# A change to a kernel

A Trainium2 kernel in raw Bass. Each change is traced through the code before it is run; then its result is given, and at the end why.

## The inputs

The reference program's inputs, by name, type and shape:

~~~text
x: float32 [4, 1024, 256]
ctx_1024: float32 [4, 77, 256]
mask_BxSxS2_bk1: bool [4, 1024, 77]
L0_attn_Wq: float32 [256, 256]
L0_attn_bq: float32 [256]
L0_attn_Wk: float32 [256, 256]
L0_attn_bk: float32 [256]
L0_attn_Wv: float32 [256, 256]
L0_attn_bv: float32 [256]
L0_attn_Wo: float32 [256, 256]
L0_attn_bo: float32 [256]
L0_attn_W_cross: float32 [16, 16, 16]
L0_attn_shift_weights: float32 [16, 8]
L0_attn_gate: float32 [16]
L0_xattn_Wq: float32 [256, 256]
L0_xattn_Wk: float32 [256, 256]
L0_xattn_Wv: float32 [256, 256]
L0_xattn_Wo: float32 [256, 256]
L0_ffn_w_gate: int32 [768, 256]
L0_ffn_w_up: int32 [768, 256]
L0_ffn_w_down: int32 [256, 768]
~~~

## The kernel

This version passes the check below. Parts that the changes do not touch are left out, as marked.

~~~python
from contextlib import ExitStack
import concourse.bass as bass
from concourse import mybir
F32 = mybir.dt.float32
F32R = mybir.dt.float32r
BF16 = mybir.dt.bfloat16
I32 = mybir.dt.int32
U8 = mybir.dt.uint8
ALU = mybir.AluOpType
ACT = mybir.ActivationFunctionType
AX = mybir.AxisListType.X
P = 128
NEG = -1.0e30
EPS = 1e-5
HG = 4
# ... lines 16 to 18 left out
def need(eng, semaphore, count):
    if count > 0:
        eng.wait_ge(semaphore, count)
def program(nc, x, ctx_t, mask_t, Wq, bq, Wk_t, bk, Wv_t, bv, Wo_t, bo, W_cross, shift_w, gate,
            xWq, xWk, xWv, xWo, gate_t, up_t, down_t, out):
    B, S, D = x.shape
    S2 = ctx_t.shape[2]
    H, HD = W_cross.shape[0], W_cross.shape[1]
    MS = shift_w.shape[1]
    HID = gate_t.shape[1]
    KT = D // P
    HT = HID // P
    CH = 512
    J = CH // P
    G = B * H // HG
    GB = H // HG
    HP = P // HD
    SK = 80
# ... lines 37 to 39 left out
    VW = 2 * HD
    VC = HD + 1
    NKT = S // P
    NB = 3
    SCALE = float(HD) ** -0.5
    WSCALE = 1.0 / 127.0
    NCH = B * S // CH
    DT = S * H // P
    assert (D, HD, S, S2 <= SK, HG * VW, NCH) == (256, 16, 1024, True, P, 2 * B)
    def dram(name, shape, dt):
        return nc.dram_tensor(name, shape, dt, kind="Internal").ap()
    qk3 = dram("qk3", (2, B, KT, 3, P, S), BF16)
    vs = dram("vs", (G, P, NKT, VC * HG), F32)
# ... lines 53 to 60 stand in the diff
    with root:
        side = ["left"]
        def sb(scope, name, shape, dt=F32):
            return scope.enter_context(nc.sbuf_tensor(name, shape, dt, side=side[0]))
        def sem(name):
            return root.enter_context(nc.semaphore(name))
        def sems(name, n):
            return [sem(f"{name}{i}") for i in range(n)]
        bank = [root.enter_context(nc.psum_tensor(f"bank{i}", [P, 512], F32)) for i in range(8)]
# ... lines 70 to 77 left out
        tri_q = sb(root, "tri_q", [P, HG, P], BF16)
        tri_k = sb(root, "tri_k", [P, HG, P], BF16)
        negid = sb(root, "negid", [MR, HG, SK], BF16)
        sel = sb(root, "sel", [3 * H, KT, P], BF16)
        mhalf = sb(root, "mhalf", [P, J])
        ones = sb(root, "ones", [P, 512], BF16)
        minus = sb(root, "minus", [2, 512], BF16)
        xres = sb(root, "xres", [P, NCH, J, D])
        wo = sb(root, "wo", [P, KT, D])
# ... lines 87 to 93 stand in the diff
                nc.vector.bn_stats(stat[:, j], src[:, j]).then_inc(s_sum, 1)
            v.wait_ge(s_sum, NSUM * c + J)
            even, odd = stat[:, :, 1], stat[:, :, 4]
            nc.vector.tensor_tensor(mom[:, 1], even, odd, ALU.add).then_inc(s_sum, 1)
            nc.vector.tensor_tensor(mom[:, 2], even, odd, ALU.subtract).then_inc(s_sum, 1)
            nc.vector.tensor_tensor(mom[:, 3], stat[:, :, 2], stat[:, :, 5], ALU.add).then_inc(s_sum, 1)
            v.wait_ge(s_sum, NSUM * c + J + 3)
            nc.vector.tensor_scalar(mom[:, 0], mom[:, 1], 0.5 * sign, None, ALU.mult).then_inc(s_sum, 1)
            nc.vector.scalar_tensor_tensor(mom[:, 4], mom[:, 2], 0.25, mom[:, 2], ALU.mult, ALU.mult).then_inc(s_sum, 1)
            nc.vector.tensor_scalar(mom[:, 5], mom[:, 3], 1.0 / D, EPS, ALU.mult, ALU.add).then_inc(s_sum, 1)
            v.wait_ge(s_sum, NSUM * c + J + 6)
            nc.vector.tensor_tensor(ve, mom[:, 4], mom[:, 5], ALU.add).then_inc(s_sum, 1)
        def cut_products(dst, terms):
            n = 0
            for a, b in terms:
                for i, j in ((0, 0), (0, 1), (1, 0)):
                    mm = nc.tensor.matmul(dst, a[:, i], b[:, j], start=(n == 0), stop=(n == 3 * len(terms) - 1))
# ... lines 111 to 156 left out
        s_con = sem("a_con")
# ... lines 158 to 190 left out
        def qkv_sync(sp):
# ... lines 192 to 234 left out
            for u in range(2):
                sp.wait_ge(so[u], 64 * B)
                sp.wait_ge(vo[u], 16 * B)
            sp.wait_ge(ko, 16 * KT)
            sp.wait_ge(s_later, 16 * 4)
        def qkv_gpsimd(g):
# ... lines 241 to 245 left out
            nc.gpsimd.affine_select(out=blk[:], in_=blk[:], compare_op=ALU.is_ge, fill=0.0,
                                    base=0, pattern=[[-HD, HP], [0, HD]], channel_multiplier=1).then_inc(s_g, 1)
# ... lines 248 to 252 left out
            nc.gpsimd.affine_select(out=blk[:], in_=blk[:], compare_op=ALU.is_ge, fill=0.0,
                                    base=HD - 1, pattern=[[HD, HP], [0, HD]], channel_multiplier=-1).then_inc(s_g, 1)
            g.wait_ge(s_g, 8)
            def weight_low(raw, w, which):
                g.wait_ge(s_wh, which + 1)
                nc.gpsimd.tensor_tensor(w[:, 1], raw[:], w[:, 0].bitcast(F32), ALU.subtract).then_inc(s_kl, 1)
            nc.gpsimd.memset(trif[:], 0.0).then_inc(s_con, 1)
            nc.gpsimd.memset(self_[:], 0.0).then_inc(s_con, 1)
# ... lines 261 to 267 stand in the diff
                                    base=0, pattern=[[1, P]], channel_multiplier=-1).then_inc(s_con, 1)
            for part in range(3):
                nc.gpsimd.affine_select(out=self_[:], in_=self_[:], compare_op=ALU.not_equal, fill=1.0,
                                        base=-H * part, pattern=[[-HP, KT], [-1, HP], [0, HD]],
                                        channel_multiplier=1).then_inc(s_con, 1)
                g.wait_ge(s_con, 8 + part)
            power1(g, 0)
            weight_low(n_k, wk, 0)
            weight_low(n_v, wv, 1)
            for h in range(HG):
                nc.gpsimd.tensor_copy(tri_q[:, h, :], trif[:, 0, :]).then_inc(s_con, 1)
                nc.gpsimd.tensor_copy(tri_k[:, h, :], trif[:, 1, :]).then_inc(s_con, 1)
                nc.gpsimd.tensor_scalar(negid[:, h, :], ident[0:MR, 0:SK], NEG, None, ALU.mult).then_inc(s_con, 1)
            nc.gpsimd.tensor_copy(identb[:], ident[:]).then_inc(s_con, 1)
            nc.gpsimd.tensor_copy(sel[:], self_[:]).then_inc(s_con, 1)
            g.wait_ge(s_con, 10 + 3 * HG + 2)
            g.wait_ge(s_kl, 2)
            def low(c, n):
                g.wait_ge(s_m, 4 * c + n + 1)
                nc.gpsimd.tensor_tensor(parts[:, c % 2, n, part_at(n, 2)], rest[:, n], parts[:, c % 2, n, part_at(n, 1)],
                                        ALU.subtract).then_inc(s_lo, 1)
# ... lines 289 to 538 left out
        NST = len(st_units)
# ... lines 540 to 542 left out
        ring = [("m", i) for i in range(len(mx_units))]
        ring.insert(n_half + 4, ("t", 0))
        ring.append(("t", 1))
        NMX = len(ring)
        NPS, LAG, LATE = 16, 3, 3
        MXB, STB, PVB = (0, 1, 2), (3, 4, 5), (6, 7)
        NMB, NSB = len(MXB), len(STB)
        plan, at = [], 0
        for u in range(NST):
# ... lines 552 to 556 left out
            upto = max(0, u - LATE + 1) * (NMX - 1) // (NST - LATE)
            plan += [("r", n, 1) for n in range(at, upto)]
            at = upto
# ... lines 560 to 587 left out
        NOUT = 16 * (HG + 1)
# ... lines 589 to 605 left out
        def self_sync(sp):
            def maxima(g, c):
                sp.wait_ge(s_mxe, g * NMX + ring.index(("t", c)) + 1)
                sp.dma_start(stq[g % NB][R:RM, c].rearrange("a h q -> a (h q)"),
                             mrow[:, g % 2, c]).then_inc(md[g % 2][c], 16)
            def store(g):
                b, i = g // GB, g % GB
                sp.wait_ge(s_u, 2 * g + 2)
                for h in range(HG):
                    row = HD * (HG * (i % 2) + h)
                    sp.dma_start(oall[row:row + HD, b, i // 2],
                                 u_out[h * VW:h * VW + HD, g % 2]).then_inc(us[g % 2], 16)
                rows = S // DT * HG
                sp.dma_start(den[rows * i:rows * (i + 1), b],
                             u_out[HD:P:VW, g % 2].rearrange("a (c t) -> a c t", t=DT)).then_inc(us[g % 2], 16)
# ... lines 621 to 648 left out
        def self_vector(v, first):
            def item(g, n):
                kind, m = ring[n]
                N = g * NMX + n
                src = bank[MXB[N % NMB]]
                v.wait_ge(s_mxf, N + 1)
                if kind == "t":
                    nc.vector.tensor_copy(mrow[:, g % 2, m], src[0:32, 0:P // 2].bitcast(BF16)).then_inc(s_mxe, 1)
                    return
                half, k, r, h0, hb, _, w, _ = mx_units[m]
                nc.vector.tensor_reduce(pm[:, k, h0:h0 + hb, r],
                                        src[:, 0:hb * w].rearrange("p (h w) -> p h w", h=hb),
                                        AX, ALU.max).then_inc(s_mxe, 1)
                if m == n_half - 1 or m == len(mx_units) - 1:
                    parts_of_max(g, half, N)
# ... lines 664 to 686 left out
        def self_scalar(a):
# ... lines 688 to 696 left out
            for g in range(G):
                for u, (half, kt, h0, hb, q0, n, diag) in enumerate(st_units):
                    U = g * NST + u
# ... lines 700 to 708 left out
        def self_tensor(t, first):
            def maxima(g, n):
                i, N = g % NB, g * NMX + n
                kind, m = ring[n]
                dst = bank[MXB[N % NMB]]
                if n == 0:
                    t.wait_ge(ld[i], 16 * NLD * (g // NB + 1))
                need(t, s_mxe, N + 1 - NMB)
                if kind == "t":
                    t.wait_ge(s_mt, 2 * g + m + 1)
                    nc.tensor.transpose(dst[0:32, 0:P // 2].bitcast(BF16),
                                        mt[:, m].rearrange("p t m -> p (t m)"), identb[:]).then_inc(s_mxf, 1)
                    return
                half, k, r, h0, hb, k0, w, diag = mx_units[m]
                for h in range(hb):
                    mm = nc.tensor.matmul(dst[:, h * w:(h + 1) * w],
                                          stq[i][0:R, half, h0 + h, r * P:(r + 1) * P],
                                          stk[i][0:R, h0 + h, k0:k0 + w],
                                          start=(h == 0), stop=not diag, skip_group_check=True)
                if diag:
                    mm = nc.tensor.matmul(dst[:, 0:hb * w].rearrange("p (h w) -> p h w", h=hb)[:, :, w - P:w],
                                          identb[:], tri_q[:, 0:hb], start=False, stop=True, skip_group_check=True)
                mm.then_inc(s_mxf, 1)
            def scores(g, u):
                i, U = g % NB, g * NST + u
                half, kt, h0, hb, q0, n, diag = st_units[u]
# ... lines 735 to 737 left out
                dst = bank[STB[U % NSB]]
                for h in range(hb):
                    mm = nc.tensor.matmul(dst[:, h * n:(h + 1) * n],
                                          stk[i][0:RM, h0 + h, kt * P:(kt + 1) * P], stq[i][0:RM, half, h0 + h, q0:q0 + n],
                                          start=(h == 0), stop=not diag, skip_group_check=True)
                if diag:
                    mm = nc.tensor.matmul(dst[:, 0:hb * n].rearrange("p (h n) -> p h n", h=hb)[:, :, 0:P],
                                          identb[:], tri_k[:, 0:hb], start=False, stop=True, skip_group_check=True)
                mm.then_inc(s_st, 1)
            def products(g, s):
                half, kt, first, end, fresh, last, q0, n, hb = sets[s]
# ... lines 749 to 751 left out
                for h in range(HG):
                    mm = nc.tensor.matmul(bank[PVB[half]][h * VW:h * VW + VC, q0:512], va[g % NB][:, kt, :, h],
# ... lines 754 to 797 left out
        OB, QB, BB, EB = (0, 1), (4, 5), (6, 7), 2
        TB2 = (2, 3)
# ... lines 800 to 832 left out
        def project2(t, c):
            t.wait_ge(s_on, KT * (c + 1))
            for w in range(2):
                need(t, s_x1, 2 * (c - 1) + w + 1)
                for i in range(2):
                    for k in range(KT):
                        mm = nc.tensor.matmul(bank[OB[w]][:, i * D:(i + 1) * D],
# ... lines 840 to 842 left out
        def sums2(v, c):
            u = c % 3
            v.wait_ge(s_xb, c + 1)
            for w in range(2):
                v.wait_ge(s_pj, 2 * c + w + 1)
                x_ = xres[:, c, 2 * w:2 * w + 2].rearrange("p j d -> p (j d)")
# ... lines 849 to 961 left out
        def mid_tensor(t):
            def turn(c):
                t.wait_ge(cs_xn, J * (c + 1))
                for k in range(KT):
                    need(t, cs_xt, KT * (c - 1) + k + 1)
                    for j in range(J):
                        mm = nc.tensor.transpose(bank[TB2[k]][:, j * P:(j + 1) * P],
                                                 cxn[:, c % 2, j, k * P:(k + 1) * P], ident[:])
                    mm.then_inc(cs_tr, 1)
            project2(t, 2)
            turn(0)
            t.wait_ge(s_u, 2 * G)
            for k in range(KT):
                spread(t, 3, k)
            for c in range(NCH):
                t.wait_ge(cs_xt, KT * (c + 1))
                for n in range(KT):
                    need(t, cs_r, KT * (c - 1) + n + 1)
                    for k in range(KT):
                        mm = nc.tensor.matmul(bank[QB[n]][:], xwq[:, k, n * P:(n + 1) * P], cxnt[:, c % 2, k],
                                              start=(k == 0), stop=(k == KT - 1))
                    mm.then_inc(cs_q, 1)
                if c + 4 < NCH:
                    for k in range(KT):
                        spread(t, c + 4, k)
                if c + 1 < NCH:
                    turn(c + 1)
                if c + 3 < NCH:
# ... lines 990 to 1009 stand in the diff
        s_mk = sem("d_mk")
        xs_set = sem("d_set")
        xs_mxf = sem("d_mxf")
        xs_mxe = sem("d_mxe")
        xs_cmb = sem("d_cmb")
        xs_mt = sem("d_mt")
        xmd = [sems(f"d_md{i}", 2) for i in range(2)]
# ... lines 1017 to 1019 left out
        xs_u = sem("d_u")
        xus = sems("d_us", 2)
        s_iw = sems("d_iw", 3)
# ... lines 1023 to 1025 left out
        def load_keys(sp):
            sp.wait_ge(s_u, 2 * G)
            for slot, first, number in K_RUNS:
                for o in range(KT):
                    sp.dma_start(xstk[HD * slot:HD * (slot + number), o * HP:(o + 1) * HP]
                                 .rearrange("p h b s -> p h (b s)"),
                                 xk3[o, first:first + number].rearrange("c (r h) s -> (c r) h s", h=HP)).then_inc(s_kx, 16)
            sp.dma_start(mku[0:S2], mask_t).then_inc(s_mu, 16)
        def load_later(sp):
            sp.wait_ge(s_pad, 2)
            sp.dma_start(mk[S2:MR].rearrange("p b s -> p (b s)").rearrange("p (n s) -> p n s", s=512),
                         ones[S2:MR, None, :].to_broadcast([MR - S2, B * S // 512, 512])).then_inc(xs_set, 16)
            sp.dma_start(xstk[R:RM].rearrange("p h b s -> p (h b s)").rearrange("p (n s) -> p n s", s=512),
                         minus[:, None, :].to_broadcast([2, H * B * SK // 512, 512])).then_inc(xs_set, 16)
        def load_weight(sp, n):
            if n == 2:
                sp.wait_ge(s_fl, NPC)
            src = (gate_t, up_t, down_t)[n]
            sp.dma_start(iw[:, n % 2].rearrange("p (t n) -> p t n", n=src.shape[1]),
                         src.rearrange("(t p) n -> p t n", p=P)).then_inc(s_iw[n], 16)
# ... lines 1046 to 1054 left out
        def ffn_weight_low(g, x):
# ... lines 1056 to 1058 left out
            nc.gpsimd.tensor_tensor(piece(w[:, 1], j), iw[:, n % 2, j * PW:(j + 1) * PW].bitcast(F32),
                                    piece(w[:, 0], j).bitcast(F32), ALU.subtract).then_inc(s_fl, 1)
        def masks(a):
            a.wait_ge(s_mu, 16)
            nc.scalar.activation(mk[0:S2], mku[0:S2], ACT.Identity).then_inc(s_mk, 1)
        def load_cross(sp, g):
            b, i = g // GB, g % GB
            for slot, first, number in Q_RUNS:
                for c in range(2):
                    sp.dma_start(xstq[i][HD * slot:HD * (slot + number), c],
                                 xq3[b, i // 2, first:first + number, :, c * 512:(c + 1) * 512]
                                 .rearrange("c (r h) s -> (c r) h s", h=HP)
# ... lines 1071 to 1154 stand in the diff
            for g in range(G):
                for u in range(NST2):
                    U = g * NST2 + u
                    a.wait_ge(xs_st, U + 1)
                    need(a, xs_pv, U + 1 - NPS2)
                    nc.scalar.activation(xprob[:, U % NPS2], bank[STB[U % NSB]][0:SK, :], ACT.Exp).then_inc(xs_ex, 1)
                    if u == NST2 - 1:
                        outputs(g, 0)
                    if g and u == LAG2:
                        outputs(g - 1, 1)
                    if u == NST2 - 2 and 1 <= g <= 3 * NPC:
# ... lines 1166 to 1178 stand in the diff
                                        xmt[:, m].rearrange("p t m -> p (t m)"), identb[:]).then_inc(xs_mxf, 1)
                    return
                for h in range(HG):
                    nc.tensor.matmul(dst[:, h * SK:(h + 1) * SK], xstq[i][0:R, m // 4, h, m % 4 * P:(m % 4 + 1) * P],
                                     xstk[0:R, i * HG + h, b], start=(h == 0), stop=False, skip_group_check=True)
                nc.tensor.matmul(dst[:, 0:HG * SK], mk[:, b, m * P:(m + 1) * P], negid[:].rearrange("k h l -> k (h l)"),
                                 start=False, stop=True, skip_group_check=True).then_inc(xs_mxf, 1)
            def scores(g, u):
                i, b, U = g % GB, g // GB, g * NST2 + u
                half, h = u // HG, u % HG
                if h == 0:
                    t.wait_ge(xmd[g % 2][half], 16 * (g // 2 + 1))
                need(t, xs_ex, U + 1 - NSB)
                dst = bank[STB[U % NSB]]
                q = slice(half * 512, half * 512 + 512)
                at = (i * HG + h) * B * SK + b * SK
                cols = min(P, H * B * SK - at)
                nc.tensor.matmul(dst[0:cols, :], xstk[:].rearrange("p h b s -> p (h b s)")[0:RM, at:at + cols],
                                 xstq[i][0:RM, half, h], start=True, stop=False, skip_group_check=True)
                nc.tensor.matmul(dst[0:cols, :], negid[:].rearrange("k h l -> k (h l)")[:, 0:cols], mk[:, b, q],
                                 start=False, stop=True, skip_group_check=True).then_inc(xs_st, 1)
            def products(g, half):
                i, b = g % GB, g // GB
# ... lines 1202 to 1235 stand in the diff
        es_sum = sem("e_sum")
        es_pow = sem("e_pow")
        es_xn = sem("e_xn_")
        es_tr = sem("e_tr")
        es_xh = sem("e_xh")
        es_xt = sem("e_xt")
        es_gu = sem("e_gu")
        es_sg = sem("e_sg_")
        es_h = sem("e_h")
        es_hh = sem("e_hh")
        es_hl = sem("e_hl")
# ... lines 1247 to 1284 stand in the diff
            v.wait_ge(es_pow, c + 1)
            need(v, es_tr, KT * (c - 1))
# ... lines 1287 to 1310 stand in the diff
                sp.wait_ge(yd[u], 16 * B)
        def ffn_gpsimd(g):
            def hidden_low(c, h):
                g.wait_ge(es_hh, HT * c + h + 1)
                nc.gpsimd.tensor_tensor(ht[:, c % 2, 1, h], hf[:, h % 2], ht[:, c % 2, 0, h].bitcast(F32),
                                        ALU.subtract).then_inc(es_hl, 1)
            hidden_low(0, 0)
            hidden_low(0, 1)
            for c in range(NCH):
                more = c + 1 < NCH
                if more:
                    power3(g, c + 1)
# ... lines 1323 to 1330 stand in the diff
                    hidden_low(c + 1, 1)
        def ffn_vector(v):
            def hidden(c, h):
                if h == 0:
                    need(v, es_y, 2 * (c - 1))
                v.wait_ge(es_sg, HT * c + h + 1)
                need(v, es_hl, HT * c + h - 1)
                nc.vector.tensor_tensor(hf[:, h % 2], bank[5 + 2 * (h % 2)][:], sg[:, h % 2], ALU.mult).then_inc(es_h, 1)
                v.wait_ge(es_h, HT * c + h + 1)
                nc.vector.tensor_copy(ht[:, c % 2, 0, h], hf[:, h % 2]).then_inc(es_hh, 1)
            def turned_low(c):
                for k in range(KT):
# ... lines 1343 to 1360 stand in the diff
                hidden(c, 5)
                if more:
                    hidden(c + 1, 0)
                    hidden(c + 1, 1)
# ... lines 1365 to 1371 stand in the diff
                                            xres[:, c, 2 * w:2 * w + 2].rearrange("p j d -> p (j d)"),
                                            ALU.add).then_inc(es_yo, 1)
        def ffn_scalar(a):
            def turned(c):
                need(a, es_gu, HT * (c - 1))
                for k in range(KT):
                    a.wait_ge(es_tr, KT * c + k + 1)
                    nc.scalar.activation(exnt[:, c % 2, 0, k], bank[TB2[k]][:], ACT.Identity).then_inc(es_xh, 1)
            def silu(c, h):
                a.wait_ge(es_gu, HT * c + h + 1)
# ... lines 1382 to 1386 left out
            for c in range(NCH):
                more = c + 1 < NCH
# ... lines 1389 to 1396 left out
        def ffn_tensor(t):
            def turn(c):
                t.wait_ge(es_xn, J * (c + 1))
                for k in range(KT):
                    need(t, es_xt, KT * (c - 1) + k + 1)
                    for j in range(J):
                        mm = nc.tensor.transpose(bank[TB2[k]][:, j * P:(j + 1) * P],
                                                 exn[:, c % 2, j, k * P:(k + 1) * P], ident[:])
                    mm.then_inc(es_tr, 1)
            def gate_up(c, h):
                if h == 0:
                    t.wait_ge(es_xt, KT * (c + 1))
                need(t, es_h, HT * c + h - 1)
                for w_, o in ((wg, 4), (wu, 5)):
# ... lines 1411 to 1435 stand in the diff
                gate_up(c, HT - 1)
                if more:
                    gate_up(c + 1, 0)
                    gate_up(c + 1, 1)
                down(c)
        qkv.close()
        keep = root.enter_context(ExitStack())
        oall = sb(keep, "oall", [P, B, KT, S])
        rd = sb(keep, "rd", [3 * H, B, S], BF16)
# ... lines 1445 to 1464 left out
        cross = root.enter_context(ExitStack())
        xpm = sb(cross, "xpm", [P, 2, HG, 4])
        xmt = sb(cross, "xmt", [P, 2, 2, HG * 4], BF16)
        xmrow = sb(cross, "xmrow", [2 * HG * 4, 2, 2, P], BF16)
        xstk = sb(cross, "xstk", [P, H, B, SK], BF16)
        mk = sb(cross, "mk", [MR, B, S], BF16)
        xstq = [sb(cross, f"xstq{i}", [P, 2, HG, 512], BF16) for i in range(GB - 1)]
        side[0] = "left"
# ... lines 1473 to 1481 stand in the diff
        erstd = sb(ffn_left, "e_rstd", [P, 2, J])
        exn = sb(ffn_left, "e_xn", [P, 2, J, D])
        wg = sb(ffn_left, "wg", [P, 2, KT, HID], F32R)
        wu = sb(ffn_left, "wu", [P, 2, KT, HID], F32R)
# ... lines 1486 to 1493 stand in the diff
        last = root.enter_context(ExitStack())
        yo = sb(last, "e_yo", [P, 2, J, D])
        exnt = sb(last, "e_xnt", [P, 2, 2, KT, CH], F32R)
        sg = sb(last, "e_sg", [P, 2, CH])
        hf = sb(last, "e_hf", [P, 2, CH])
        ht = sb(last, "e_ht", [P, 2, 2, HT, CH], F32R)
        with nc.Block() as block:
            @block.sync
            def _(sp):
# ... lines 1503 to 1513 left out
            def _(g):
# ... lines 1515 to 1523 left out
            def _(v):
# ... lines 1525 to 1537 left out
            def _(a):
# ... lines 1539 to 1547 left out
            def _(t):
# ... lines 1549 to 1560 left out
def kernel(**inputs):
# ... lines 1562 to 1594 left out
    for name, a in laid:
        a = np.ascontiguousarray(a)
        arrays[name] = a
        args.append(nc.dram_tensor(name, a.shape, mybir.dt.from_np(a.dtype), kind="ExternalInput").ap())
# ... lines 1599 to 1602 left out
~~~

## The check

Each version is built for the chip and then run in the instruction-level simulator with its race detector on. The run must end, and the outputs must be finite and agree with the reference within bounds. A version can fail by a data race, a semaphore race, a deadlock, NaN or inf, wrong values, a read of memory that it has not written, or a refusal by the build. The simulator fills memory that was never written with NaN and refuses most reads of bytes that still belong to an earlier tile. The race detector takes semaphore waits and drains, with what follows from them, as order. Queue order serves between TensorE's matmuls and transposes, except in the row-tile case below; on another engine it does not order a compute instruction's write after an earlier compute instruction's read, whatever the distance. It also counts as data races, when nothing orders them, two engines on one PSUM bank and 32-partition quadrant, reads included; two matmuls from different row tiles of one tiling mode into one bank and quadrant; and two Pool instructions in which different Q7 cores both read or both write the same 16 partitions, the cores being counted from each operand's start partition. A wait on an engine's compute instruction covers its earlier compute instructions. Most reads of SBUF or PSUM bytes last written under another tensor's name are refused, padding included.

## Change 1, to the kernel above

~~~diff
--- before.py
+++ after.py
@@ -53,8 +53,7 @@
     rd3 = dram("rd3", (B, 3, H, S), BF16)
     xq3 = dram("xq3", (B, KT, 3, P, S), BF16)
     xk3 = dram("xk3", (KT, 3, P, B * SK), BF16)
-    od2 = dram("od2", (G, HG, 2, HD, S), F32)
-    rdn2 = dram("rdn2", (G * HG, S), F32)
+    xrd3 = dram("xrd3", (B, 3, H, S), BF16)
     xv = x.rearrange("b (h j p) d -> (b h) p j d", j=J, p=P)
     ov = out.rearrange("b (h j p) d -> (b h) p j d", j=J, p=P)
     root = ExitStack()
@@ -87,7 +86,7 @@
         xwq = sb(root, "xwq", [P, KT, D])
         xwo = sb(root, "xwo", [P, KT, D])
         bo_b = sb(root, "bo_b", [P, D])
-        vx = sb(root, "vx", [SK, B, H, VW])
+        vx = sb(root, "vx", [SK, B, H, VC])
         NSUM = J + 7
         def moments(v, s_sum, c, src, stat, mom, ve, sign=1.0):
             for j in range(J):
@@ -261,7 +260,7 @@
             nc.gpsimd.memset(vx[:], 0.0).then_inc(s_con, 1)
             nc.gpsimd.memset(kp[:], 0.0).then_inc(s_con, 1)
             g.wait_ge(s_con, 4)
-            nc.gpsimd.memset(vx[0:S2, :, :, HD:VW], 1.0).then_inc(s_con, 1)
+            nc.gpsimd.memset(vx[0:S2, :, :, HD:VC], 1.0).then_inc(s_con, 1)
             nc.gpsimd.affine_select(out=trif[:, 0, :], in_=trif[:, 0, :], compare_op=ALU.is_ge, fill=NEG,
                                     base=0, pattern=[[-1, P]], channel_multiplier=1).then_inc(s_con, 1)
             nc.gpsimd.affine_select(out=trif[:, 1, :], in_=trif[:, 1, :], compare_op=ALU.is_ge, fill=NEG,
@@ -990,20 +989,45 @@
                     project2(t, c + 3)
             t.wait_ge(cs_xt, KT * NCH)
             t.wait_ge(cs_r, KT * NCH)
-        ring2 = [("m", i) for i in range(8)]
-        ring2.insert(6, ("t", 0))
-        ring2.append(("t", 1))
-        NMX2, NST2, NPS2, LAG2, AHEAD, LATE2 = len(ring2), 2 * HG, 8, 3, 2, 2
-        plan2, at = [], 0
+        NST2, NPS2, LAG2, AHEAD, LATE2 = 2 * HG, 8, 3, 2, 2
+        def cross_items(g):
+            todo = [[] for u in range(NST2)]
+            b, i = g // GB - 1, g % GB
+            if b >= 0 and i == 2:
+                todo[4].append(("s", 2 * b, 0))
+                todo[5].append(("s", 2 * b, 1))
+                todo[7].append(("o", 2 * b, 0))
+            if b >= 0 and i == 3:
+                todo[0].append(("o", 2 * b, 1))
+                todo[1].append(("s", 2 * b + 1, 0))
+                todo[2].append(("s", 2 * b + 1, 1))
+                todo[4].append(("o", 2 * b + 1, 0))
+                todo[6].append(("o", 2 * b + 1, 1))
+            if g + AHEAD - 1 < G:
+                todo[LATE2].append(("t", g + AHEAD - 1, 1))
+            if g + AHEAD < G:
+                ring = maxima_of(g + AHEAD)
+                for n, item in enumerate(ring):
+                    todo[LATE2 + n * (NST2 - LATE2) // len(ring)].append(item)
+            return todo
+        def maxima_of(g):
+            return [("m", g, m) for m in range(6)] + [("t", g, 0)] + [("m", g, m) for m in range(6, 8)]
+        lead2 = []
+        for g in range(AHEAD):
+            lead2 += maxima_of(g)
+            if g + 1 < AHEAD:
+                lead2.append(("t", g, 1))
+        steps2 = [cross_items(g) for g in range(G)]
+        order2 = lead2 + [item for step in steps2 for due in step for item in due]
+        place2 = {item: n for n, item in enumerate(order2)}
+        NMX2 = len(order2)
+        N_LATE = NCH - 2
+        plan2 = []
         for u in range(NST2):
             plan2.append(("s", u, 0))
-            if u == LATE2:
-                plan2.append(("r", NMX2 - 1, AHEAD - 1))
             plan2 += [("p", half, -1) for half in range(2) if HG * (half + 1) - 1 == NST2 + u - LAG2]
             plan2 += [("p", half, 0) for half in range(2) if HG * (half + 1) - 1 == u - LAG2]
-            upto = max(0, u + 1 - LATE2) * (NMX2 - 1) // (NST2 - LATE2)
-            plan2 += [("r", n, AHEAD) for n in range(at, upto)]
-            at = upto
+            plan2.append(("r", u, 0))
         xld = sems("d_ld", GB)
         s_kx = sem("d_kx")
         s_mu = sem("d_mu")
@@ -1071,84 +1095,80 @@
                                  [:, HG * (i % 2):HG * (i % 2 + 1)]).then_inc(xld[i], 16)
         def cross_sync(sp, first):
             def maxima(g, c):
-                sp.wait_ge(xs_mxe, g * NMX2 + ring2.index(("t", c)) + 1)
+                sp.wait_ge(xs_mxe, place2["t", g, c] + 1)
                 sp.dma_start(xstq[g % GB][R:RM, c].rearrange("a h q -> a (h q)"),
                              xmrow[:, g % 2, c]).then_inc(xmd[g % 2][c], 16)
-            def store(g):
-                sp.wait_ge(xs_u, 2 * g + 2)
-                sp.dma_start(od2[g:g + 1].rearrange("a h w r t -> (a h w r) t"), xu[:, g % 2]).then_inc(xus[g % 2], 16)
             if first:
                 maxima(0, 0)
                 maxima(0, 1)
                 maxima(1, 0)
                 return
             for g in range(G):
+                b, i = g // GB - 1, g % GB
                 if g + GB - 1 < G:
                     need(sp, xs_st, g * NST2)
                     load_cross(sp, g + GB - 1)
                 if g + 1 < G:
                     maxima(g + 1, 1)
+                if b >= 0 and i == 2:
+                    load_shares3(sp, b)
                 if g:
-                    store(g - 1)
+                    store_sums3(sp, g - 1)
                 if g + AHEAD < G:
                     maxima(g + AHEAD, 0)
-                if g < 2:
-                    load_weight(sp, g)
-                if g == 6:
-                    load_weight(sp, 2)
-                b = g // GB - 1
-                if b >= 0 and g % GB == 1:
-                    for w in range(2):
-                        sp.wait_ge(xus[w], 16 * 2 * (b + 1))
-                    load_den2(sp, b)
-                if b >= 0 and g % GB == 2:
-                    store_inverse(sp, b)
-                if 7 <= g < 7 + 2 * KT:
-                    load_ffn(sp, (g - 7) // KT, [(g - 7) % KT])
-            store(G - 1)
+                if g in (0, 3, 7):
+                    load_weight(sp, (0, 3, 7).index(g))
+                if b >= 0 and i == 1:
+                    store_shares3(sp, b)
+            store_sums3(sp, G - 1)
         def cross_gpsimd(g):
             for x in range(3 * NPC):
                 ffn_weight_low(g, x)
-            for c in range(2):
-                quotients3(g, c)
             power3(g, 0)
         def cross_vector(v, first):
-            def item(g, n):
-                kind, m = ring2[n]
-                N = g * NMX2 + n
+            def item(N):
+                kind, g, m = order2[N]
                 src = bank[MXB[N % NMB]]
                 v.wait_ge(xs_mxf, N + 1)
                 if kind == "t":
                     nc.vector.tensor_copy(xmrow[:, g % 2, m], src[0:32, 0:P // 2].bitcast(BF16)).then_inc(xs_mxe, 1)
-                    return
-                half, r = m // 4, m % 4
-                nc.vector.tensor_reduce(xpm[:, half, :, r], src[:, 0:HG * SK].rearrange("p (h w) -> p h w", h=HG),
-                                        AX, ALU.max).then_inc(xs_mxe, 1)
-                if r == 3:
-                    v.wait_ge(xs_mxe, N + 1)
-                    top = xpm[:, half].rearrange("p h r -> p (h r)")
-                    nc.vector.tensor_copy(xmt[:, half, 0], top).then_inc(xs_cmb, 1)
-                    v.wait_ge(xs_cmb, 2 * g + half + 1)
-                    nc.vector.tensor_tensor(xmt[:, half, 1], top, xmt[:, half, 0], ALU.subtract).then_inc(xs_mt, 1)
+                elif kind == "s":
+                    o = sums_of(g, m)
+                    nc.vector.tensor_tensor(o, src[:], o, ALU.mult).then_inc(xs_mxe, 1)
+                elif kind == "o":
+                    x_ = xres[:, g, 2 * m:2 * m + 2].rearrange("p j d -> p (j d)")
+                    nc.vector.tensor_tensor(x_, src[:], x_, ALU.add).then_inc(xs_mxe, 1)
+                else:
+                    half, r = m // 4, m % 4
+                    nc.vector.tensor_reduce(xpm[:, half, :, r], src[:, 0:HG * SK].rearrange("p (h w) -> p h w", h=HG),
+                                            AX, ALU.max).then_inc(xs_mxe, 1)
+                    if r == 3:
+                        v.wait_ge(xs_mxe, N + 1)
+                        top = xpm[:, half].rearrange("p h r -> p (h r)")
+                        nc.vector.tensor_copy(xmt[:, half, 0], top).then_inc(xs_cmb, 1)
+                        v.wait_ge(xs_cmb, 2 * g + half + 1)
+                        nc.vector.tensor_tensor(xmt[:, half, 1], top, xmt[:, half, 0], ALU.subtract).then_inc(xs_mt, 1)
             if first:
-                for n in range(AHEAD * NMX2 - 1):
-                    item(n // NMX2, n % NMX2)
+                for N in range(len(lead2)):
+                    item(N)
                 return
+            N = len(lead2)
             for g in range(G):
-                if g + 1 < G:
-                    item(g + 1, NMX2 - 1)
-                if g + AHEAD < G:
-                    for n in range(NMX2 - 1):
-                        item(g + AHEAD, n)
-                b = g // GB - 1
-                if b >= 0 and g % GB == 1:
-                    inverse(v, b)
-            sums3(v, 0)
-            normalise3(v, 0)
+                for due in steps2[g]:
+                    for _ in due:
+                        item(N)
+                        N += 1
+                b, i = g // GB - 1, g % GB
+                if b >= 0 and i == 1:
+                    shares3(v, b)
+                if g == G - 3:
+                    moments3(v, 0)
+                if g == G - 2:
+                    normalise3(v, 0)
         def cross_scalar(a):
             def outputs(g, c):
                 if c == 0:
-                    need(a, xus[g % 2], 16 * (g // 2))
+                    need(a, xus[g % 2], NOUT * (g // 2))
                 a.wait_ge(xs_pv, g * NST2 + HG * (c + 1))
                 nc.scalar.activation(xu[:, g % 2, c * 512:(c + 1) * 512], bank[PVB[c]][:],
                                      ACT.Identity).then_inc(xs_u, 1)
@@ -1166,13 +1186,21 @@
                         ffn_weight_high(a, g - 1)
             outputs(G - 1, 1)
         def cross_tensor(t, first):
-            def maxima(g, n):
-                i, b, N = g % GB, g // GB, g * NMX2 + n
-                kind, m = ring2[n]
+            def item(N):
+                kind, g, m = order2[N]
+                i, b = g % GB, g // GB
                 dst = bank[MXB[N % NMB]]
-                if n == 0:
+                if kind == "m" and m == 0:
                     t.wait_ge(xld[i], 32 * len(Q_RUNS) * (b + 1))
                 need(t, xs_mxe, N + 1 - NMB)
+                if kind == "s":
+                    t.wait_ge(s_rl2, 16 * (g // 2 + 1))
+                    nc.tensor.matmul(dst[:], sel[:, m], shares_of(g), start=True, stop=True).then_inc(xs_mxf, 1)
+                    return
+                if kind == "o":
+                    t.wait_ge(xs_mxe, place2["s", g, KT - 1] + 1)
+                    project3(dst, g, m).then_inc(xs_mxf, 1)
+                    return
                 if kind == "t":
                     t.wait_ge(xs_mt, 2 * g + m + 1)
                     nc.tensor.transpose(dst[0:32, 0:P // 2].bitcast(BF16),
@@ -1202,34 +1230,34 @@
                 need(t, xs_u, 2 * g + half - 1)
                 t.wait_ge(xs_ex, g * NST2 + HG * (half + 1))
                 for h in range(HG):
-                    mm = nc.tensor.matmul(bank[PVB[half]][h * VW:(h + 1) * VW, :], vx[:, b, i * HG + h],
+                    mm = nc.tensor.matmul(bank[PVB[half]][h * VW:h * VW + VC, :], vx[:, b, i * HG + h],
                                           xprob[:, (g * NST2 + half * HG + h) % NPS2], start=True, stop=True)
                 mm.then_inc(xs_pv, HG)
             if first:
                 t.wait_ge(s_kx, 16 * KT * len(K_RUNS))
                 t.wait_ge(s_mk, 1)
                 t.wait_ge(xs_set, 32)
-                for n in range(AHEAD * NMX2 - 1):
-                    maxima(n // NMX2, n % NMX2)
+                for N in range(len(lead2)):
+                    item(N)
                 return
+            N = len(lead2)
             for g in range(G):
                 for what, which, ahead in plan2:
-                    if g == G - 1 and what == "s" and which == NST2 - 3:
-                        t.wait_ge(xs_mxe, G * NMX2)
-                        project3(t, 0)
                     if what == "s":
                         scores(g, which)
                     elif what == "p" and g + ahead >= 0:
                         products(g + ahead, which)
-                    elif what == "r" and g + ahead < G:
-                        maxima(g + ahead, which)
+                    elif what == "r":
+                        for _ in steps2[g][which]:
+                            item(N)
+                            N += 1
             for half in range(2):
                 if HG * (half + 1) - 1 > NST2 - 1 - LAG2:
                     products(G - 1, half)
-        eld = sems("e_ld", 2)
-        s_den2 = sem("e_den")
         s_rd2 = sem("e_rd")
-        s_inv = sem("e_inv")
+        s_rs2 = sem("e_rs")
+        s_rl2 = sem("e_rl")
+        es_bc = sem("e_bc")
         es_on = sem("e_on")
         es_op = sem("e_op")
         es_x2 = sem("e_x2_")
@@ -1247,38 +1275,57 @@
         es_y = sem("e_y")
         es_yo = sem("e_yo_")
         yd = sems("e_yd", 2)
-        def load_den2(sp, b):
-            sp.dma_start(den2[:, b], od2[b * GB:(b + 1) * GB, :, 1, 0]
-                         .rearrange("g h (c t) -> (g h) c t", t=DT)).then_inc(s_den2, 16)
-        def inverse(v, b):
-            v.wait_ge(s_den2, 16 * (b + 1))
-            nc.vector.reciprocal(den2[:, b], den2[:, b]).then_inc(s_rd2, 1)
-        def store_inverse(sp, b):
-            sp.wait_ge(s_rd2, b + 1)
-            sp.dma_start(rdn2[b * H:(b + 1) * H].rearrange("h (c t) -> (h c) t", t=DT), den2[:, b]).then_inc(s_inv, 16)
-        def load_ffn(sp, c, ks=range(KT)):
-            b, u = c // 2, c % 2
-            sp.wait_ge(s_inv, 16 * (b + 1))
-            need(sp, es_op, 2 * (c - 1))
-            for k in ks:
-                sp.dma_start(oin2[:, u, k], od2[b * GB + 2 * k:b * GB + 2 * k + 2, :, 0, :, u * CH:(u + 1) * CH]
-                             .rearrange("g h r t -> (g h) r t")).then_inc(eld[u], 16)
-                sp.dma_start(din2[:, u, k], rdn2[b * H + HP * k:b * H + HP * (k + 1), None, u * CH:(u + 1) * CH]
-                             .to_broadcast([HP, HD, CH])).then_inc(eld[u], 16)
-        def quotients3(g, c):
-            u = c % 2
-            g.wait_ge(eld[u], 64 * (c // 2 + 1))
-            nc.gpsimd.tensor_tensor(oin2[:, u], oin2[:, u], din2[:, u], ALU.mult).then_inc(es_on, 1)
+        def store_sums3(sp, g):
+            b, i = g // GB, g % GB
+            if i == 0 and b >= 2:
+                sp.wait_ge(xs_mxe, place2["o", 2 * (b - 2) + 1, 1] + 1)
+            sp.wait_ge(xs_u, 2 * g + 2)
+            for h in range(HG):
+                row = HD * (HG * (i % 2) + h)
+                sp.dma_start(oall2[row:row + HD, b % 2, i // 2],
+                             xu[h * VW:h * VW + HD, g % 2]).then_inc(xus[g % 2], 16)
+            rows = S // DT * HG
+            sp.dma_start(den2[rows * i:rows * (i + 1), b % 2],
+                         xu[HD:P:VW, g % 2].rearrange("a (c t) -> a c t", t=DT)).then_inc(xus[g % 2], 16)
+        def store_shares3(sp, b):
+            sp.wait_ge(s_rd2, 5 * (b + 1))
+            sp.dma_start(xrd3[b].rearrange("c h (k t) -> (h k) c t", t=DT), xr3[:, b % 2]).then_inc(s_rs2, 16)
+        def load_shares3(sp, b):
+            sp.wait_ge(s_rs2, 16 * (b + 1))
+            sp.dma_start(rd2[:, b % 2], xrd3[b].rearrange("c h s -> (c h) s")).then_inc(s_rl2, 16)
+        def shares3(v, b):
+            for w in range(2):
+                v.wait_ge(xus[w], NOUT * 2 * (b + 1))
+            need(v, s_rs2, 16 * (b - 1))
+            n, q = 5 * b, b % 2
+            nc.vector.reciprocal(den2[:, q], den2[:, q]).then_inc(s_rd2, 1)
+            for part in range(2):
+                v.wait_ge(s_rd2, n + 2 * part + 1)
+                nc.vector.tensor_copy(xr3[:, q, part], den2[:, q]).then_inc(s_rd2, 1)
+                v.wait_ge(s_rd2, n + 2 * part + 2)
+                if part == 0:
+                    nc.vector.tensor_tensor(den2[:, q], den2[:, q], xr3[:, q, 0], ALU.subtract).then_inc(s_rd2, 1)
+                else:
+                    nc.vector.tensor_tensor(xr3[:, q, 2], den2[:, q], xr3[:, q, 1], ALU.subtract).then_inc(s_rd2, 1)
+        def sums_of(c, k):
+            return oall2[:, c // 2 % 2, k, c % 2 * CH:(c % 2 + 1) * CH]
+        def shares_of(c):
+            return rd2[:, c // 2 % 2, c % 2 * CH:(c % 2 + 1) * CH]
+        def project3(dst, c, w):
+            for i in range(2):
+                for k in range(KT):
+                    mm = nc.tensor.matmul(dst[:, i * D:(i + 1) * D], sums_of(c, k)[:, (2 * w + i) * P:(2 * w + i + 1) * P],
+                                          xwo[:, k], start=(k == 0), stop=(k == KT - 1))
+            return mm
         def power3(g, c):
             g.wait_ge(es_sum, NSUM * (c + 1))
             need(g, es_xn, J * (c - 1))
             nc.gpsimd.tensor_tensor(erstd[:, c % 2], eve[:, c % 2], mhalf[:], ALU.pow).then_inc(es_pow, 1)
-        def sums3(v, c):
-            for w in range(2):
-                v.wait_ge(es_op, 2 * c + w + 1)
-                x_ = xres[:, c, 2 * w:2 * w + 2].rearrange("p j d -> p (j d)")
-                nc.vector.tensor_tensor(x_, bank[OB[w]][:], x_, ALU.add).then_inc(es_x2, 1)
-            v.wait_ge(es_x2, 2 * c + 2)
+        def moments3(v, c):
+            if c < N_LATE:
+                v.wait_ge(xs_mxe, place2["o", c, 1] + 1)
+            else:
+                v.wait_ge(es_x2, 2 * (c - N_LATE) + 2)
             moments(v, es_sum, c, xres[:, c], estat[:, c % 2], emom[:, c % 2], eve[:, c % 2])
         def normalise3(v, c):
             u = c % 2
@@ -1287,24 +1334,11 @@
             for j in range(J):
                 nc.vector.tensor_scalar(exn[:, u, j], xres[:, c, j], emom[:, u, 0, j:j + 1], erstd[:, u, j:j + 1],
                                         ALU.subtract, ALU.mult).then_inc(es_xn, 1)
-        def project3(t, c):
-            t.wait_ge(es_on, c + 1)
-            for w in range(2):
-                need(t, es_yo, 2 * (c - 2) + w + 1)
-                for i in range(2):
-                    for k in range(KT):
-                        mm = nc.tensor.matmul(bank[OB[w]][:, i * D:(i + 1) * D],
-                                              oin2[:, c % 2, k, (2 * w + i) * P:(2 * w + i + 1) * P], xwo[:, k],
-                                              start=(k == 0), stop=(k == KT - 1))
-                mm.then_inc(es_op, 1)
+        LATE_AT = (1, 2)
         def ffn_sync(sp):
-            for w in range(2):
-                sp.wait_ge(xus[w], 16 * (G // 2))
-            load_den2(sp, B - 1)
-            store_inverse(sp, B - 1)
+            store_shares3(sp, B - 1)
+            load_shares3(sp, B - 1)
             for c in range(NCH):
-                if c + 2 < NCH:
-                    load_ffn(sp, c + 2)
                 sp.wait_ge(es_yo, 2 * c + 2)
                 sp.dma_start(ov[c], yo[:, c % 2]).then_inc(yd[c % 2], 16)
             for u in range(2):
@@ -1323,8 +1357,6 @@
                 hidden_low(c, 2)
                 hidden_low(c, 3)
                 hidden_low(c, 4)
-                if c + 2 < NCH:
-                    quotients3(g, c + 2)
                 hidden_low(c, 5)
                 if more:
                     hidden_low(c + 1, 0)
@@ -1343,18 +1375,32 @@
                     v.wait_ge(es_xh, KT * c + k + 1)
                     nc.vector.tensor_tensor(exnt[:, c % 2, 1, k], bank[TB2[k]][:], exnt[:, c % 2, 0, k].bitcast(F32),
                                             ALU.subtract).then_inc(es_xt, 1)
+            def quotients3(x):
+                for k in range(KT):
+                    v.wait_ge(es_bc, KT * x + k + 1)
+                    o = sums_of(N_LATE + x, k)
+                    nc.vector.tensor_tensor(o, bank[TB2[k]][:], o, ALU.mult).then_inc(es_on, 1)
+            def sums3(x):
+                for w in range(2):
+                    v.wait_ge(es_op, 2 * x + w + 1)
+                    x_ = xres[:, N_LATE + x, 2 * w:2 * w + 2].rearrange("p j d -> p (j d)")
+                    nc.vector.tensor_tensor(x_, bank[OB[w]][:], x_, ALU.add).then_inc(es_x2, 1)
             turned_low(0)
-            inverse(v, B - 1)
             hidden(0, 0)
             hidden(0, 1)
+            shares3(v, B - 1)
             for c in range(NCH):
                 more = c + 1 < NCH
+                if c in LATE_AT:
+                    quotients3(c - 1)
                 if more:
-                    sums3(v, c + 1)
+                    moments3(v, c + 1)
                 hidden(c, 2)
                 if more:
                     normalise3(v, c + 1)
                 hidden(c, 3)
+                if c in LATE_AT:
+                    sums3(c - 1)
                 hidden(c, 4)
                 if more:
                     turned_low(c + 1)
@@ -1365,7 +1411,7 @@
                 need(v, yd[c % 2], 16 * (c // 2))
                 if c == 0:
                     for w in range(2):
-                        v.wait_ge(xus[w], 16 * (G // 2))
+                        v.wait_ge(xus[w], NOUT * (G // 2))
                 for w in range(2):
                     v.wait_ge(es_y, 2 * c + w + 1)
                     nc.vector.tensor_tensor(yo[:, c % 2, 2 * w:2 * w + 2].rearrange("p j d -> p (j d)"), bank[OB[w]][:],
@@ -1411,25 +1457,37 @@
                     mm = cut_products(bank[o + 2 * (h % 2)][:],
                                       [(w_[:, :, k, h * P:(h + 1) * P], exnt[:, c % 2, :, k]) for k in range(KT)])
                 mm.then_inc(es_gu, 1)
+            def spread3(x):
+                t.wait_ge(s_rl2, 16 * B)
+                for k in range(KT):
+                    nc.tensor.matmul(bank[TB2[k]][:], sel[:, k], shares_of(N_LATE + x), start=True, stop=True).then_inc(es_bc, 1)
             def down(c):
                 t.wait_ge(es_hl, HT * (c + 1))
-                if c + 1 < NCH:
-                    t.wait_ge(es_x2, 2 * (c + 1) + 2)
+                if c in LATE_AT:
+                    t.wait_ge(es_x2, 2 * c)
                 for w in range(2):
+                    need(t, es_yo, 2 * (c - 1) + w + 1)
                     for i in range(2):
                         tok = slice((2 * w + i) * P, (2 * w + i + 1) * P)
                         mm = cut_products(bank[OB[w]][:, i * D:(i + 1) * D],
                                           [(ht[:, c % 2, :, h, tok], wd[:, :, h]) for h in range(HT)])
                     mm.then_inc(es_y, 1)
             t.wait_ge(s_fl, 3 * NPC)
+            t.wait_ge(xs_mxe, NMX2)
             turn(0)
             gate_up(0, 0)
             gate_up(0, 1)
             for c in range(NCH):
                 more = c + 1 < NCH
-                if more:
-                    project3(t, c + 1)
-                for h in range(2, HT - 1):
+                if c in LATE_AT:
+                    spread3(c - 1)
+                gate_up(c, 2)
+                if c in LATE_AT:
+                    t.wait_ge(es_on, KT * c)
+                    for w in range(2):
+                        t.wait_ge(es_yo, 2 * (c - 1) + w + 1)
+                        project3(bank[OB[w]], N_LATE + c - 1, w).then_inc(es_op, 1)
+                for h in range(3, HT - 1):
                     gate_up(c, h)
                 if more:
                     turn(c + 1)
@@ -1473,9 +1531,10 @@
         mid_only.close()
         keep.close()
         ffn_left = root.enter_context(ExitStack())
-        oin2 = sb(ffn_left, "oin2", [P, 2, KT, CH])
-        din2 = sb(ffn_left, "din2", [P, 2, KT, CH])
-        den2 = sb(ffn_left, "den2", [P, B, DT])
+        oall2 = sb(ffn_left, "oall2", [P, 2, KT, S])
+        rd2 = sb(ffn_left, "rd2", [3 * H, 2, S], BF16)
+        den2 = sb(ffn_left, "den2", [P, 2, DT])
+        xr3 = sb(ffn_left, "xr3", [P, 2, 3, DT], BF16)
         estat = sb(ffn_left, "e_stat", [P, 2, J, 6])
         emom = sb(ffn_left, "e_mom", [P, 2, 6, J])
         eve = sb(ffn_left, "e_ve", [P, 2, J])
@@ -1486,8 +1545,8 @@
         wd = sb(ffn_left, "wd", [P, 2, HT, D], F32R)
         cross_left = root.enter_context(ExitStack())
         xu = sb(cross_left, "xu", [P, 2, S])
+        xprob = sb(cross_left, "xprob", [SK, NPS2, 512])
         iw = sb(cross_left, "iw", [P, 2, KT * HID], I32)
-        xprob = sb(cross_left, "xprob", [SK, NPS2, 512])
         xstq.append(sb(cross_left, f"xstq{GB - 1}", [P, 2, HG, 512], BF16))
         cross_left.close()
         cross.close()
~~~

### Trace

1. The hunks in order.
 - DRAM: `od2`, `rdn2` go, `xrd3` comes. `vx` shrinks from VW=32 to VC=17 columns, with its memset.
 - Schedule: `ring2` becomes `order2`/`place2`/`steps2`. `("s",c,k)` and `("o",c,w)` items join m and t on banks 0-2 under `xs_mxf`/`xs_mxe`.
 - Cross sync: `store_sums3`, `store_shares3`, `load_shares3`; weights load at g 0, 3, 7. Pool loses its quotients.
 - Cross vector and tensor: the new items, `shares3`, `moments3`, and 17-row PV products.
 - FFN: the last two chunks go through `spread3`, `quotients3`, `project3`, `sums3`; `down` has new waits.
 - SBUF: `oin2`, `din2` become `oall2`, `rd2`, `xr3`; `den2` is two-slot; `xprob` and `iw` swap.

2. Products. `bank[PVB[half]][h * VW:h * VW + VC, :]` with `vx[:, b, i * HG + h]` is 17 rows from 17 weight columns, at 0, 32, 64, 96. `outputs` copies all 128 rows of the bank. Are rows 17-31 of each quadrant never written? The printed self products also write only VC rows. The mid phase names `BB` = (6,7), the same banks under the same tensor names, and ffn-style full-height spreads are called there, but the body of `spread` is left out. The stale rows go only into `xu` rows that no new store reads: `xu[h*VW:h*VW+HD]` and `xu[HD:P:VW]`. Harmless if those banks were once written in full, which the hidden lines must settle.

3. Lead order. Old: ten entries of g=0, then nine of g=1. New `lead2`: m0-5, t0, m6, m7, t1 for g=0, then nine for g=1. Identical, 19 items. Step 0 then has t(1,1) at u=2, followed by the nine maxima items of group 2 at u = 2,2,3,4,4,5,6,6,7. PE and DVE walk the same lists, so N agrees.

4. Does a single `xpm`/`xmt` survive? Group g+2's maxima follow t(g+1,1) in the list. PE's t item waits `xs_mt`, and the later `xs_mxf` wait on DVE covers the transpose and the reads. `xs_cmb` stays at 2g+half+1. `xmrow` for (g+2,0) is rewritten after PE passed `scores(g,0)`, which waited `xmd`. Closed.

5. Denominators. `rows` = 1024/128*4 = 32 and `DT`=128. Group i puts head 4i+h, piece k in row 8(4i+h)+k. `"c h (k t) -> (h k) c t"` uses the same row, and `"(c h) s"` gives 48 rows in the order of `sel`. `oall2` row 16(4(i%2)+h) under k=i//2 matches head order for `xwo`. `shares3` counts: reciprocal 1, copy 2, subtract 3, copy 4, subtract 5, each waited before the next; `store_shares3` waits 5(b+1). Closed.

6. First use, b=0. SP iterations 1-4 store groups 0-3, each five DMAs of 16 = 80 = `NOUT`. DVE `shares3(0)` after step 5 waits 160 on both `xus`. SP stores shares at the end of iteration 5, and loads in iteration 6 after `maxima(7,1)`. PE waits `s_rl2` 16 at step 6, u=4; t(7,1) was at u=2. So SP can arrive. At step 6, u=7, `o` waits place of s(0,1)+1; that s was at u=5. No cycle.

7. Can a DMA wait be met by other increments? Store 4 on `xus[0]` follows `outputs(4,0)`, which waited 160, and store 2 follows `outputs(2,0)`, which waited 80. `s_rs2`: `load_shares3(b)` waits 16(b+1) before the next store. `s_rl2`: load b+1 is issued long after PE waited on load b, through the `xs_mxe` and `xs_u` waits of SP. Closed.

8. Buffer reuse. Batch 2 overwrites `oall2[:,0]`; `store_sums3` for group 8 waits `place2["o",1,1] + 1`, a DVE read of the projection, hence after PE read the sums and after all earlier s writes. `den2[:,0]`: SP waited `s_rd2` 5. `xr3[:,0]`: `need(v, s_rs2, 16*(b-1))` = 16. `rd2[:,0]`: last read in step 7; SP's later maxima waits cover it. Closed.

9. Residual. `("o",c,w)` reads and writes `xres[:,c]` in place. The earlier normalisation reads precede the mid `turn`, which waits `cs_xn`; the DVE `xs_mxf` wait inherits that. `moments3(0)` at g=G-3 waits the o place. `normalise3(0)` at G-2 waits `power3`, behind all `ffn_weight_low`. Could that cycle? It would if the last weight piece came in ACT's last group. `NPC` is left out; for the old load at g=6 it must be at least 3, and 1536 columns do not split in 5, so with G=16 it is 3 or 4 and the last piece is at g=9 or 12. B is 4 by the printed shape of `x`; 16 groups fit the old `7 + 2 * KT` range. Weight 2 now loads at SP g=7; with `NPC`=3, ACT blocks at g=7, u=6. SP's iteration 7 needs PE's t(9,0) at u=6, placed after products and before anything that needs more from ACT. No cycle.

10. FFN start. `t.wait_ge(xs_mxe, NMX2)` frees banks 0-2. Bank 3 is free because the final product waits every `xs_ex`. Banks 6/7 are read by `outputs`; gate_up(0,0) waits `es_xt`, behind `es_xh` from ACT, queued after those outputs. Closed.

11. Late chunk, c=1. Banks 2,3 last held turn(1), and gate_up(1,0) waited `es_xt` 4, so `spread3(0)` is ordered; it waits 16B. DVE supplies `shares3(B-1)` after hidden(0,1), before any wait on PE's spread. `quotients3(0)` follows output(0) on DVE, and PE reaches the spread after down(0): no cycle. `project3` waits `es_on` 2 and `es_yo` 1, 2. `sums3(0)` gives `es_x2` 2, and down(1) waits 2. turn(2) comes after the `es_on` wait, so banks 2/3 are free. c=2: 4, `es_yo` 3, 4, `es_x2` 4. c=3: down needs only `es_yo` 5, 6.
 `moments3(NCH-2)` waits `es_x2` 2, produced at c=1; with NCH=8 it runs at c=5. Closed.

12. Aliasing after the swap. `yo` (8192 bytes) lies on `xu` (8192) if `last` starts there; DVE waits `xus` at `NOUT*(G//2)`. `exnt` (16384) now lies on `xprob` (8*512*4 = 16384); ACT writes it after `es_tr`, when PE has read every slot. `sg`, `hf`, `ht` come after `es_gu`, itself after `s_fl`. Into cross: the first `oall2` store follows `xs_u`, hence `xs_pv`, hence all mid PE reads. Closed on printed lines.

13. Space, B=4. `ffn_left` head: 8192+8192+2048 = 18432 becomes 16384+4096+1024+1536 = 23040, +4608; `vx` gives back 4*16*15*4 = 3840. Net +768. Cross peak:
 - printed root tensors 49552;
 - `ffn_left` 23040+448+8192+36864 = 68544;
 - `cross_left` 8192+16384+12288+8192 = 45056;
 - right side 128+64+1024+10240+8192+24576 = 44224.
 The sum is 207376 of about 208 KiB usable (212992) by the Trainium skill's SBUF page. That leaves about 5,450 bytes for the root lines left out (identity tiles and the like). Likely, not certain.

14. Operands. The `sel` matmul is bf16 with K=48. The quotient and residual adds take one PSUM and one SBUF input on VectorE, which the Trainium skill's PSUM page permits. Two accumulation groups per bank in `project3` run one after the other. All legal.

15. Weighing. No fault was reached. The riskiest new access is the batch-2 store into `oall2[:,0]`, closed by `sp.wait_ge(xs_mxe, place2["o", 2 * (b - 2) + 1, 1] + 1)`. What remains is the unprinted space total and the stale PSUM rows. The forecast is a pass.

Verdict before the run: it passes the check (chance of passing: 82 in 100).

### Result

The version passed the check. It also gave the right result on a Trainium2 chip.

## Why change 1 passed

A near version failed with a data race:

~~~text
PsumBankConflict: PSUM bank conflict (core 0): PE WRITE(bank2) and the earlier DVE READ(bank2) both use PSUM bank 2, partitions 0-31, and nothing orders them: the earlier instruction is DVE instruction #1388 and engine PE is only synchronized with DVE instructions through #1387.
Prior Instruction I-3955 : DVE TensorTensor wait:S[d_mxf]>=183 out=[dt.float32@xres_set+5120:[[8192, 128], [1, 512]]] in=[dt.float32@bank2_set:[[512, 128], [1, 512]], dt.float32@xres_set+5120:[[8192, 128], [1, 512]]] op=AluOpType.add  update:S[d_mxe]++1
[cut]
~~~

From that version to this one:

~~~diff
--- before.py
+++ after.py
@@ -1474,4 +1474,5 @@
                     mm.then_inc(es_y, 1)
             t.wait_ge(s_fl, 3 * NPC)
+            t.wait_ge(xs_mxe, NMX2)
             turn(0)
             gate_up(0, 0)
~~~

The place most exposed is the hand-over from the cross phase to the FFN on TensorE. With B=4, `order2` holds 128 m, 32 t, 12 s and 12 o items, so `NMX2` is 184. The last three are s(5,1) at N=181, o(5,0) at N=182 and o(5,1) at N=183.

N=182 uses `bank[MXB[N % NMB]]`, bank 2. DVE reads it after `xs_mxf` 183 and adds into `xres` at 5·1024 = 5120, exactly the instruction in the message. The next TensorE writer of bank 2 is `turn(0)`, since `TB2 = (2, 3)`.

Without the added line, PE's furthest wait on these items is `place2["s", g, KT - 1] + 1` = 182, which covers N=181, likely #1387. The ring wait for N=183 asks only 181. `t.wait_ge(es_xn, J * (c + 1))` is met by `normalise3(v, 0)` after step 14, before step 15's items. So #1388 stays unordered.

`t.wait_ge(xs_mxe, NMX2)` asks for 184 and covers both last reads. Before the change, `t.wait_ge(xs_mxe, G * NMX2)` before `project3(t, 0)` did this job; the change removes it. The check's rule on two engines in one bank and quadrant decides, and the Trainium skill's PSUM page calls such an overlap a hardware error.

The trace in hindsight. The forecast was right. Step 10 decided it: it quotes `xs_mxe, NMX2` as what frees banks 0-2, though without naming N=182 or showing that `es_xn` falls short. Step 15 ranked the `oall2` store as riskiest instead.

Step 13 is false in one term: "128+64+1024" takes `xmt` as 64 bytes. `[P, 2, 2, HG * 4]` in BF16 is 2·2·16·2 = 128, so the right side is 44288, the total 207440 and the remainder about 5,400.

Step 2 (the body of `spread`), step 9 (`NPC`) and step 13 (root tensors) rested on left-out lines. The pass settles that the kernel fits, that the stale PSUM rows trip no check, and that the late weight loads do not deadlock.

To carry over. When a change puts new consumers at the end of a bank ring and removes the wait that closed the phase, compute the last items' banks and check that the next phase's first TensorE write waits for the last read, not merely for an earlier event on the same engine.
